# A change to a kernel

A Trainium2 kernel in raw Bass. Each change is traced through the code before it is run; then its result is given, and at the end why.

## The inputs

From the reference program:

~~~python
kernel_name = 'mk_perceiver_d1_seqx_r4_7192e1'
~~~

The reference program's inputs, by name, type and shape:

~~~text
x: float32 [8, 64, 256]
ctx_1024: float32 [8, 1601, 256]
L0_xattn_Wq: float32 [256, 256]
L0_xattn_bq: float32 [256]
L0_xattn_Wk: float32 [256, 256]
L0_xattn_bk: float32 [256]
L0_xattn_Wv: float32 [256, 256]
L0_xattn_bv: float32 [256]
L0_xattn_Wo: float32 [256, 256]
L0_xattn_bo: float32 [256]
L0_attn_Wq: float32 [256, 256]
L0_attn_bq: float32 [256]
L0_attn_Wk: float32 [256, 256]
L0_attn_bk: float32 [256]
L0_attn_Wv: float32 [256, 256]
L0_attn_bv: float32 [256]
L0_ffn_centroids: float32 [8, 256]
L0_ffn_routing_bias: float32 [8]
L0_ffn_Wfc_r: float32 [8, 1024, 256]
L0_ffn_Wproj_r: float32 [8, 256, 1024]
L0_ffn_Wfc_sh: float32 [2, 1024, 256]
L0_ffn_Wproj_sh: float32 [2, 256, 1024]
~~~

## The kernel

This version passes the check below. Parts that the changes do not touch are left out, as marked.

~~~python
from contextlib import ExitStack
import concourse.bass as bass
from concourse import mybir
ALU = mybir.AluOpType
ACT = mybir.ActivationFunctionType
AX_X = mybir.AxisListType.X
F32 = mybir.dt.float32
F32R = mybir.dt.float32r
U32 = mybir.dt.uint32
P = 128
D = 256
C = D // P
B, SQ, KV = 8, 64, 1601
T = B // 2
N = B * SQ
F = 1024
J = F // P
SHARED, ROUTED, TOP = 2, 8, 2
KT = -(-KV // P)
KREM = KV - (KT - 1) * P
BANK = 512
SCH = -(-KV // BANK)
TG = -(-KT // 4)
# ... lines 24 to 27 left out
OVER = (TOP * N - ROUTED) // P
SLOTS = ROUTED + OVER
DIRECT = 2
RING = 4
LEAD = 3
HALF = N // 2
UNITS = 2 * SHARED * J
TAIL = 2
XWQT, XWKT, XWVT, XWO, AWQ, AWK, AWVT = range(7)
XBQ, XBK, XBV, ABQ, ABK, CENT = range(6)
NCOLS = CENT + ROUTED
WARM = 10
def scols(ch):
    return slice(ch * BANK, min(KV, (ch + 1) * BANK))
def plan():
    order = []
    def having(first, *names):
        return [(name, first) for name in names] if first >= 0 else []
    for t in range(T - 1):
        c, late = t - 1, t - 2
        order += [("T", t, 0), *having(late, "probT"), ("T", t, 1), *having(c, "mixT"), ("T", t, 2),
                  *having(late, "z"), ("T", t, 3), *having(c, "proj"), *having(late, "norm3"), *having(c, "norm2")]
        if t == 0:
            order += [("bias_folds", ), ("W", t, 0, 4)]
# ... lines 52 to 58 stand in the diff
              ("W", t, 2, 4), ("split", 1), ("split", 2), ("split", 3), ("split", 4), ("W", t, 4, 8), ("xn2T", c),
              ("W", t, 8, 9), ("xn3T", late), ("W", t, 9, 12), ("split", 5), ("xl", late), ("W", t, 12, KT),
              ("tq", c), ("v", c), ("mixT", t), ("sc", c), ("hid", 0), ("split", 6), ("proj", t), ("route", 0),
              ("hid", 1), ("route", 1), ("split", 7), ("norm2", t), ("split", 8), ("split", 9), ("exp2", c),
              ("feat", 0), ("feat", 1), ("hid", 2), ("hid", 3), ("xn2T", t), ("probT", c), ("hid", 4), ("feat", 2),
              ("tq", t), ("down", 0), ("sc", t), ("z", c), ("feat", 3), ("hid", 5), ("hid", 6), ("v", t), ("exp2", t),
              ("down", 1), ("norm3", c), ("feat", 4), ("probT", t), ("down", 2), ("xn3T", c), ("z", t), ("down", 3),
              ("hid", 7), ("feat", 5), ("down", 4), ("norm3", t), ("feat", 6), ("xl", c), ("feat", 7), ("down", 5),
              ("xn3T", t), ("xl", t), ("down", 6), ("route", 2), ("route", 3), ("rz", ), ("hid", 8), ("sigmoid", ),
              ("top2", ), ("indices", ), ("hid", 9), ("down", 7), ("hot", ), ("hid", 10), ("feat", 8), ("feat", 9),
              ("hid", 11), ("down", 8), ("choices", ), ("gap", ), ("down", 9), ("hid", 12), ("rank", ), ("feat", 10),
              ("feat", 11), ("place", ), ("feat", 12), ("hid", 13), ("hid", 14), ("down", 10), ("down", 11),
              ("place_experts", ), ("hid", 15), ("place_rows", ), ("feat", 13), ("feat", 14), ("hid", 16),
              ("gates", ), ("down", 12), ("place_tokens", ), ("split", 10), ("split", 11), ("down", 13),
              ("split", 12), ("feat", 15), ("feat", 16), ("hid", 17), ("down", 14), ("feat", 17), ("split", 13),
              ("split", 14), ("hid", 18), ("hid", 19), ("down", 15), ("hid", 20), ("down", 16), ("down", 17),
# ... lines 75 to 81 left out
def build(nc, x_d, ctx_d, ctx_rest_d, ctxT_start_d, ctxT_rest_d, squares_d, cols_d, rows_d, experts_d, out_d, slot_x_d, results_d):
    with ExitStack() as whole:
        def sb(name, shape, dt=F32, stack=whole):
            return stack.enter_context(nc.sbuf_tensor(name, shape, dt))
# ... lines 86 to 91 left out
        ones = sb("ones", [P, P])
# ... lines 93 to 96 left out
        cols = sb("cols", [P, C, NCOLS])
        rows = sb("rows", [P, 2 * D + ROUTED])
        vecs = sb("vecs", [P, 2 * C])
        xs = sb("xs", [P, T, D])
        xn = sb("xn", [P, T, D + 2])
        xT = sb("xT", [P, C, N])
        xh = sb("xh", [P, C, N], F32R)
        xl = sb("xl", [P, C, N], F32R)
# ... lines 105 to 126 left out
        before = sb("before", [P, T, ROUTED])
# ... lines 128 to 132 left out
        after = sb("after", [P, OVER, ROUTED])
# ... lines 134 to 142 left out
        hraw = sb("hraw", [P, LEAD, HALF])
        hhi = sb("hhi", [P, LEAD, HALF], F32R)
        hlo = sb("hlo", [P, LEAD, HALF], F32R)
        slot_notes = sb("slot_notes", [P, SLOTS, 2])
        result_row = sb("result_row", [P, SLOTS], U32)
        token_of = sb("token_of", [P, 2, DIRECT])
        with ExitStack() as phase1:
            sb("room_for_expert0", [P, J, STEP_W], F32, phase1)
            ctx, ctxT = [None, None], [None, None]
            for i in range(2):
                ctx[i] = sb(f"ctx{i}", [P, 2, KT, D], F32, phase1)
                ctxT[i] = (sb(f"ctxT{i}_start", [P, 2, C, 2 * BANK], F32, phase1),
                           sb(f"ctxT{i}_rest", [P, 2, C, KV - 2 * BANK], F32, phase1))
            squares = sb("squares", [P, 7, C, D + 1], F32, phase1)
# ... lines 157 to 159 left out
            bcast = sb("bcast", [P, 3, C, P], F32, phase1)
            wrow = sb("wrow", [P, 2, D + 1], F32, phase1)
            product = sb("product", [P, D], F32, phase1)
            qT = sb("qT", [P, C, N], F32, phase1)
            prob = sb("prob", [P, KV], F32, phase1)
            probT = sb("probT", [P, KT, P], F32, phase1)
            mix = sb("mix", [P, D], F32, phase1)
            mixT = sb("mixT", [P, C, P], F32, phase1)
            xn2T = sb("xn2T", [P, C, P], F32, phase1)
            tq = sb("tq", [P, C, P], F32, phase1)
            v2 = sb("v2", [P, D], F32, phase1)
# ... lines 171 to 183 left out
        last_hi = sb("last_hi", [P, DIRECT, D], F32R)
        last_lo = sb("last_lo", [P, DIRECT, D], F32R)
# ... lines 186 to 198 left out
        token_no = sb("token_no", [P, N])
        places = sb("places", [P, DIRECT, N], F32R)
        xrow = sb("xrow", [P, RING, D + 2])
        second = sb("second", [P, T, D + 2])
        psum = whole.enter_context(nc.psum_tensor("psum", [P, 8 * BANK], F32))
        def bank(b, lo=0, n=BANK):
            return psum[:, b * BANK + lo:b * BANK + lo + n]
        PT = 4
        PO = 6
# ... lines 208 to 211 left out
        LATE_BANKS = (PO, 3, CHAIN, PT + 1)
        x_in, query_squares_in, squares_in, cols_in, rows_in = (
            sem("x_in"), sem("query_squares_in"), sem("squares_in"), sem("cols_in"), sem("rows_in"))
# ... lines 215 to 219 left out
        consts = sem("consts")
        pool_own, dve_own = sem("pool_own"), sem("dve_own")
        bcast_ready, warm_ready = sem("bcast_ready"), sem("warm_ready")
        fold_ps, fold_act, fold_dve = sem("fold_ps"), sem("fold_act"), sem("fold_dve")
# ... lines 224 to 248 left out
        results_zeroed, places_ready, combined_ps = sem("results_zeroed"), sem("places_ready"), sem("combined_ps")
        last_hi_ready, last_lo_ready = sem("last_hi_ready"), sem("last_lo_ready")
# ... lines 251 to 253 left out
            sem("slot_down_ps"), sem("y_rows_ready"), sem("y_rows_out"))
        slot_hhi_ready, slot_hlo_ready, dhi_ready, dlo_ready = (
            sem("slot_hhi_ready"), sem("slot_hlo_ready"), sem("dhi_ready"), sem("dlo_ready"))
        picked_in = [sem(f"picked{k}_in") for k in range(TOP)]
        y_ready, y_out = sem("y_ready"), sem("y_out")
        x3_ready = sem("x3_ready")
        H_BANKS, TAIL_BANKS = (0, 1, 4), (7, 5)
        SHARED_BANK = 2
        SLOT_OUT_BANKS, SLOT_X_BANK = (4, 6), 5
        ROUTE_BANK, RANK_BANK = 6, 7
        ORDER = plan()
        NORMS = {item: 2 + n for n, item in enumerate(item for item in ORDER if item[0] in ("proj", "z"))}
        def unit_at(n):
            return n // (2 * J), n % J, (n // J) % 2
        def hidden_bank(n):
            return H_BANKS[n % LEAD] if n < UNITS - TAIL else TAIL_BANKS[n - (UNITS - TAIL)]
# ... lines 270 to 276 stand in the diff
                    sp.wait_ge(scores_ps, SCH * (t - 1))
                for half, part in enumerate((ctxT_start_d, ctxT_rest_d)):
                    sp.dma_start(ctxT[t % 2][half][:, :, :, :], part[t]).then_inc(ctxT_in[t % 2][half], 16)
            def load_ctx(t):
                if t >= 2:
                    sp.wait_ge(pv_ps, t - 1)
                sp.dma_start(ctx[t % 2][:, :, 0:KT - 1, :], ctx_d[t]).then_inc(ctx_in[t % 2], 16)
                sp.dma_start(ctx[t % 2][0:KREM, :, KT - 1, :], ctx_rest_d[t]).then_inc(ctx_rest_in[t % 2], 16)
            load_ctxT(0)
            sp.dma_start(squares[:, 2:7], squares_d[:, 2:7]).then_inc(squares_in, 16)
            load_ctx(0)
            load_ctxT(1)
            sp.dma_start(rows[:, :], rows_d.partition_broadcast(P)).then_inc(rows_in, 16)
            for t in range(1, T - 1):
                load_ctxT(t + 1)
                load_ctx(t)
            load_ctx(T - 1)
            sp.dma_start(raw[0][:, :, :], experts_d[0]).then_inc(raw_in[0], 16)
            sp.wait_ge(pv_ps, T - 1)
            sp.wait_ge(scores_ps, SCH * (T - 1))
            sp.dma_start(raw[1][:, :, :], experts_d[1]).then_inc(raw_in[1], 16)
            sp.wait_ge(consts, 7)
            sp.dma_start(slot_x_d.rearrange("(s p) d -> p s d", p=P),
                         empty_row[:, :].unsqueeze(1).to_broadcast([P, SLOTS, D + 2])).then_inc(slots_zeroed, 16)
            sp.dma_start(results_d[0:TOP * N].rearrange("(s p) d -> p s d", p=P),
                         empty_row[:, 0:D].unsqueeze(1).to_broadcast([P, TOP * T, D])).then_inc(results_zeroed, 16)
            def load(b, expert):
                sp.dma_start(ring[b][:, :, :], experts_d[bass.ds(expert + SHARED, 1)].rearrange("e p j w -> p (e j) w")
                             ).then_inc(ring_in[b], 16)
            sp.wait_ge(pv_ps, T)
            load(2, 2)
            load(3, 3)
            sp.wait_ge(wlo_ready, J)
            load(0, 0)
            sp.wait_ge(wlo_ready, 2 * J)
            load(1, 1)
            slots_x = slot_x_d.rearrange("(s p) d -> p s d", p=P)
            def load_rows(b, slot):
                sp.dma_start(xrow[:, b, :], slots_x[:, bass.ds(slot, 1), :].rearrange("p s d -> p (s d)")
                             ).then_inc(xrow_in[b], 16)
            sp.wait_ge(scattered, 16 * TOP * T)
            for b in range(RING):
                load_rows(b, b)
            sp.wait_ge(expert_ready, 1)
            def feed(b, slot):
                expert = sp.value_load(expert_of[0:1, bass.ds(slot, 1)], min_val=0, max_val=ROUTED - 1)
                sp.wait_ge(noted, slot - RING + 1)
                load_rows(b, slot)
                sp.wait_ge(slot_hidden_ps, 2 * (slot - RING) + 2)
                sp.wait_ge(dlo_ready, 2 * (slot - RING) + 2)
                load(b, expert)
            with sp.Fori(1, SLOTS // RING) as turn:
                for b in range(RING):
                    feed(b, turn * RING + b)
            for b in range(SLOTS % RING):
                feed(b, SLOTS - SLOTS % RING + b)
            sp.wait_ge(y_rows_out, 16 * (SLOTS - DIRECT))
# ... lines 334 to 344 stand in the diff
            def link(ins):
                own[0] += 1
                ins.then_inc(pool_own, 1)
                pool.wait_ge(pool_own, own[0])
            pool.memset(neghalf[:, :], -0.5).then_inc(consts, 1)
            link(pool.memset(ident[:, :], 0.0))
            pool.affine_select(out=ident[:, :], in_=ident[:, :], compare_op=ALU.not_equal, fill=1.0, base=0,
                               pattern=[[-1, P]], channel_multiplier=1).then_inc(consts, 1)
            pool.memset(ones[:, :], 1.0).then_inc(consts, 1)
            link(pool.memset(mask[:, :], 0.0))
            link(pool.affine_select(out=mask[:, :], in_=mask[:, :], compare_op=ALU.is_ge, fill=MASKED, base=0,
                                    pattern=[[-1, P]], channel_multiplier=1))
            pool.memset(mask[SQ:P, 0:SQ], MASKED).then_inc(consts, 1)
            pool.wait_ge(consts, 4)
            link(pool.memset(tri[:, :], 1.0))
            pool.affine_select(out=tri[:, :], in_=tri[:, :], compare_op=ALU.is_ge, fill=0.0, base=-1,
                               pattern=[[1, P]], channel_multiplier=-1).then_inc(consts, 1)
            link(pool.memset(empty_row[:, :], 0.0))
            pool.iota(empty_row[:, D:D + 1], pattern=[[0, 1]], base=TOP * N, channel_multiplier=1,
                      allow_small_or_imprecise_dtypes=True).then_inc(consts, 1)
            pool.wait_ge(consts, 6)
# ... lines 366 to 375 left out
            pool.iota(iota8[:, :, :], pattern=[[0, T], [1, ROUTED]], base=0, channel_multiplier=0,
                      allow_small_or_imprecise_dtypes=True).then_inc(consts, 1)
            pool.wait_ge(consts, 7)
            pool.wait_ge(var_ready, 1)
            pool.tensor_tensor(rstd[:, :], veps[:, :], neghalf[:, :], ALU.pow).then_inc(rstd_ready, 1)
            for what, *args in ORDER:
                if what in ("proj", "z"):
# ... lines 383 to 387 left out
            link(pool.iota(token_no[:, :], pattern=[[1, N]], base=0, channel_multiplier=0,
                           allow_small_or_imprecise_dtypes=True))
            pool.iota(second[:, :, D], pattern=[[P, T]], base=N, channel_multiplier=1,
# ... lines 391 to 398 left out
            for k, rows_k in enumerate((xn, second)):
# ... lines 400 to 403 left out
            for t in range(T):
                pool.tensor_tensor(xs[:, t, :], xs[:, t, :], xn[:, t, 0:D], ALU.add).then_inc(x3_ready, 1)
            def place_last(n):
                slot = SLOTS - DIRECT + n
                pool.wait_ge(noted, slot + 1)
                number = slot_notes[:, slot, 0:1]
                link(pool.tensor_scalar(token_of[:, 0, n:n + 1], number, N - 0.5, float(N), ALU.is_gt, ALU.mult))
# ... lines 411 to 414 left out
            for slot in range(SLOTS - DIRECT):
                if slot == SLOTS - DIRECT - 1:
# ... lines 417 to 427 left out
        def _(pe):
            def mm(out, lhsT, rhs, first, last):
                return pe.matmul(out, lhsT, rhs, start=first, stop=last)
            def fold(b, left, right):
                for m in range(C):
                    for k in range(C):
                        ins = mm(bank(b, m * D, D), squares[:, left, k, m * P:(m + 1) * P],
                                 squares[:, right, k, 0:D], k == 0, k == C - 1)
                ins.then_inc(fold_ps, 1)
            def fold_vec(b, at, left, col):
                for m in range(C):
                    for k in range(C):
                        ins = mm(bank(b, at + m, 1), squares[:, left, k, m * P:(m + 1) * P],
                                 cols[:, k, col:col + 1], k == 0, k == C - 1)
                return ins
            def fold_row(b, spread, right):
                for k in range(C):
                    ins = mm(bank(b, 0, D + 1), bcast[:, spread, k, :], squares[:, right, k, :], k == 0, k == C - 1)
# ... lines 446 to 449 left out
            pe.wait_ge(query_squares_in, 16)
            fold(0, XWQT, XWKT)
            pe.wait_ge(cols_in, 16)
            fold_vec(1, D + 1, XWKT, XBQ)
            pe.wait_ge(bcast_ready, 1)
            fold_row(1, 0, XWQT).then_inc(fold_ps, 1)
            pe.wait_ge(consts, 7)
# ... lines 457 to 464 left out
            for t in range(T):
                pe.wait_ge(xT_sb, t // 2 + 1)
                tok = slice(t * P, (t + 1) * P)
                for m in range(C):
                    for k in range(C):
                        ins = mm(bank(PO + t // 2, (t % 2) * D + m * P, P), aq[:, k, m * P:(m + 1) * P],
# ... lines 471 to 473 left out
            def scores(t, ch):
                if t % 2 == 0 and ch == 0:
                    pe.wait_ge(q_sb, t // 2 + 1)
                if t == 0 and ch == 0:
                    pe.wait_ge(fold_act, 1)
                    pe.wait_ge(fold_dve, 1)
# ... lines 480 to 490 left out
            def transpose_probs(t, g):
# ... lines 492 to 503 left out
                for k in range(4 * g, min(4 * g + 4, KT)):
                    r = P if k < KT - 1 else KREM
# ... lines 506 to 508 left out
            def weigh(t, k0, k1):
                if k0 == 0:
                    pe.wait_ge(ctx_in[t % 2], 16 * (t // 2 + 1))
                    if t == 0:
                        pe.wait_ge(fold_dve, 2)
# ... lines 514 to 519 left out
                for k in range(k0, k1):
                    r = P if k < KT - 1 else KREM
                    if k == KT - 1:
                        pe.wait_ge(ctx_rest_in[t % 2], 16 * (t // 2 + 1))
                    for b in range(2):
                        ins = mm(bank(PO, 0, D)[b * SQ:(b + 1) * SQ, :], probT[0:r, k, b * SQ:(b + 1) * SQ],
                                 ctx[t % 2][0:r, b, k, :], k == 0, k == KT - 1)
                if k1 == KT:
                    ins.then_inc(pv_ps, 1)
            def chain_mixT(t):
                pe.wait_ge(mix_ready, t + 1)
                if t == 0:
                    pe.wait_ge(fold_dve, 4)
                if 1 <= t < T - 1:
                    pe.wait_ge(sm_ready, t)
                for c in range(C):
                    ins = pe.transpose(bank(chain_bank(t), c * P, P), mix[:, c * P:(c + 1) * P], ident[:, :])
                ins.then_inc(mixT_ps, 1)
            def chain_proj(t):
# ... lines 539 to 541 left out
                for c in range(C):
                    ins = mm(bank(chain_bank(t), 0, D), mixT[:, c, :], wvo[:, c, :], c == 0, c == C - 1)
# ... lines 544 to 563 left out
            def chain_v(t):
# ... lines 565 to 568 left out
                for c in range(C):
                    ins = mm(bank(V_BANKS[t], 0, D), xn2T[:, c, :], squares[:, AWVT, c, 0:D], c == 0, c == C - 1)
# ... lines 571 to 577 left out
            def chain_z(t):
                pe.wait_ge(prob2T_sb, t + 1)
                mm(bank(LATE_BANKS[t], 0, D), prob2T[:, :], v2[:, :], True, True).then_inc(z_ps, 1)
# ... lines 581 to 588 left out
            for m in range(C):
                for k in range(C):
                    ins = mm(bank(PT, m * D, D), squares[:, XWVT, k, m * P:(m + 1) * P],
                             squares[:, XWO, k, 0:D], k == 0, k == C - 1)
            ins.then_inc(fold_ps, 1)
            for m in range(C):
                for k in range(C):
                    ins = mm(bank(PT + 1, m * D, D), squares[:, AWQ, k, m * P:(m + 1) * P],
                             squares[:, AWK, k, 0:D], k == 0, k == C - 1)
            ins.then_inc(fold_ps, 1)
            pe.wait_ge(q_sb, 2)
            pe.wait_ge(bcast_ready, 2)
            for k in range(C):
                ins = mm(bank(PO, 0, D), bcast[:, 1, k, :], squares[:, XWO, k, 0:D], k == 0, k == C - 1)
            ins.then_inc(fold_ps, 1)
            pe.wait_ge(fold_act, 3)
            def bias_folds():
                fold_vec(CHAIN, D + 1, AWK, ABQ)
                pe.wait_ge(bcast_ready, 3)
                fold_row(CHAIN, 2, AWQ).then_inc(fold_ps, 1)
            def route(t):
                pe.wait_ge(xn3T_sb, t + 1)
                for c in range(C):
                    ins = mm(bank(ROUTE_BANK, t * ROUTED, ROUTED), xT[:, c, t * P:(t + 1) * P],
                             cols[:, c, CENT:CENT + ROUTED], c == 0, c == C - 1)
                ins.then_inc(route_ps, 1)
            def ranks():
# ... lines 616 to 618 left out
                mm(bank(RANK_BANK, 0, T * ROUTED), ones[:, :], before[:, :, :].rearrange("p t e -> p (t e)"),
                   False, True)
                mm(bank(RANK_BANK, T * ROUTED, ROUTED), ones[:, :], total[:, :], True, True).then_inc(rank_ps, 1)
            def hidden(n, tok):
# ... lines 623 to 625 left out
                for c in range(C):
                    for p, (wp, xp) in enumerate(parts):
# ... lines 628 to 630 left out
            def unit_down(n):
                e, j, half = unit_at(n)
                for p, (hp, wp) in enumerate(((hhi, 0), (hhi, 1), (hlo, 0))):
# ... lines 634 to 637 left out
                    for tile in range(2):
                        first = (e, j, p, tile) == (0, 0, 0, 0)
                        ins = pe.matmul(bank(SHARED_BANK + half, tile * D, D),
# ... lines 641 to 644 left out
            def unit_hidden(n):
# ... lines 646 to 650 left out
                hidden(n, slice(half * HALF, (half + 1) * HALF))
# ... lines 652 to 656 left out
            mine = {"T": transpose_probs, "bias_folds": bias_folds, "S": scores, "W": weigh, "mixT": chain_mixT, "proj": chain_proj,
# ... lines 658 to 660 left out
            for what, *args in ORDER:
                if what in mine:
                    mine[what](*args)
# ... lines 664 to 673 left out
            def slot_down(slot, b, half):
# ... lines 675 to 678 left out
                for j in range(4 * half, 4 * half + 4):
                    h = slice((j % 4) * P, (j % 4 + 1) * P)
                    for p, (hp, wp) in enumerate(((slot_hhi, dhi), (slot_hhi, dlo), (slot_hlo, dhi))):
# ... lines 682 to 685 left out
            def combine(n, tiles):
                pe.wait_ge(places_ready, n + 1)
                for part, ready in ((last_hi, last_hi_ready), (last_lo, last_lo_ready)):
                    pe.wait_ge(ready, n + 1)
                    for t in tiles:
                        ins = pe.matmul(bank(SHARED_BANK + t // 2, (t % 2) * D, D),
                                        places[:, n, t * P:(t + 1) * P], part[:, n, :],
                                        start=False, stop=n == DIRECT - 1 and part is last_lo, skip_group_check=True)
                ins.then_inc(combined_ps, 1)
            def slot_step(slot, b, n, last=False):
# ... lines 696 to 700 left out
                if not last:
                    slot_start(slot + 1, after, n_after)
                else:
                    unit_hidden(UNITS - 2)
                    combine(0, range(T))
                slot_down(slot, b, 1)
            pe.wait_ge(gelu_done, UNITS - TAIL)
            slot_start(0, 0, 1)
            with pe.Fori(0, SLOTS // RING) as turn:
                for b in range(RING):
                    slot_step(turn * RING + b, b, turn + 1)
            for b in range(SLOTS % RING):
                slot = SLOTS - SLOTS % RING + b
                slot_step(slot, b, SLOTS // RING + 1, last=slot == SLOTS - 1)
            unit_hidden(UNITS - 1)
# ... lines 716 to 725 stand in the diff
            for h in range(2):
                act.wait_ge(xT_ps, h + 1)
                act.activation(xT[:, :, 2 * h * P:2 * (h + 1) * P].rearrange("p c (t n) -> p t c n", t=2),
                               bank(PT + h).rearrange("p (t c n) -> p t c n", t=2, c=C), ACT.Copy
                               ).then_inc(xT_sb, 1)
            act.wait_ge(fold_dve, 1)
            for h in range(2):
                act.wait_ge(q_ps, h + 1)
                for c in range(C):
                    ins = act.activation(qT[:, c, 2 * h * P:2 * (h + 1) * P].rearrange("p (t n) -> p t n", t=2),
                                         bank(PO + h).rearrange("p (t c n) -> p t c n", t=2, c=C)[:, :, c, :],
                                         ACT.Identity, bias=vecs[:, c:c + 1])
                ins.then_inc(q_sb, 1)
            def exps(t, ch):
                act.wait_ge(nb_ready, t + 1)
# ... lines 741 to 743 left out
            def probT_copy(t, g):
# ... lines 745 to 747 left out
                if g == TG - 1:
                    ins = act.activation(probT[0:KREM, KT - 1, :], bank(PT + g % 2, 0, P)[0:KREM, :], ACT.Copy)
                else:
                    ins = act.activation(probT[:, 4 * g:4 * g + 4, :].rearrange("p k n -> p (k n)"),
                                         bank(PT + g % 2), ACT.Copy)
                ins.then_inc(probT_act, 1)
            def xn2T_copy(t):
                act.wait_ge(xn2T_ps, t + 1)
                act.activation(xn2T[:, :, :].rearrange("p c n -> p (c n)"), bank(chain_bank(t), 0, D), ACT.Copy
                               ).then_inc(xn2T_sb, 1)
            def tq_copy(t):
                act.wait_ge(tq_ps, t + 1)
                if t == 0:
                    act.wait_ge(fold_dve, 3)
# ... lines 762 to 768 left out
            def prob2T_copy(t):
                act.wait_ge(prob2T_ps, t + 1)
                act.activation(prob2T[:, :], bank(LATE_BANKS[t], 0, P), ACT.Copy).then_inc(prob2T_sb, 1)
            def xn3T_copy(t):
                tok = slice(t * P, (t + 1) * P)
                act.wait_ge(xn3T_ps, t + 1)
                act.activation(xT[:, :, tok], bank(LATE_BANKS[t], 0, D).rearrange("p (c n) -> p c n", c=C), ACT.Copy
                               ).then_inc(xn3T_sb, 1)
                act.wait_ge(xn3T_sb, t + 1)
                act.activation(xh[:, :, tok], xT[:, :, tok], ACT.Copy).then_inc(xh_ready, 1)
            def split_high(j, w):
                act.activation(parted[w][:, j, 0, :], raw[w][:, j, :], ACT.Copy).then_inc(whi_ready, 1)
# ... lines 781 to 789 left out
            def stage(n):
# ... lines 791 to 793 left out
                act.activation(hraw[:, n % LEAD, :], bank(hidden_bank(n), 0, HALF), ACT.Gelu).then_inc(gelu_done, 1)
# ... lines 795 to 797 left out
                act.activation(hhi[:, n % LEAD, :], hraw[:, n % LEAD, :], ACT.Copy).then_inc(hhi_ready, 1)
            def route():
                act.wait_ge(rz_ready, 2)
                act.activation(sg[:, :, :, :].rearrange("p a t e -> p (a t e)"),
                               rz[:, :, :, :].rearrange("p a t e -> p (a t e)"), ACT.Exp, scale=-1.0
                               ).then_inc(sig_ready, 1)
            def gates():
                act.wait_ge(gap_ready, 1)
                act.activation(gap[:, :], gap[:, :], ACT.Tanh, scale=0.5).then_inc(tanh_done, 1)
            def split_down(b, half):
                steps = slice(4 * half, 4 * half + 4)
                act.activation(dhi[b % 2][:, steps, :], ring[b][:, steps, C * P:STEP_W], ACT.Copy
# ... lines 810 to 816 left out
            act.activation(wvo[:, :, :].rearrange("p c d -> p (c d)"), bank(PT), ACT.Copy).then_inc(fold_act, 1)
            act.wait_ge(fold_ps, 4)
            act.activation(a2[:, :, :].rearrange("p c d -> p (c d)"), bank(PT + 1), ACT.Copy, scale=SCALE
                           ).then_inc(fold_act, 1)
            mine = {"T": probT_copy, "exp": exps, "xn2T": xn2T_copy, "tq": tq_copy, "exp2": exp2,
# ... lines 822 to 824 left out
            for what, *args in ORDER:
                if what in mine:
                    mine[what](*args)
            def slot_features(slot, half):
# ... lines 829 to 831 left out
                act.activation(slot_hhi[:, half, :], slot_h[:, half, :], ACT.Copy).then_inc(slot_hhi_ready, 1)
            def last_high(n, b):
                slot = SLOTS - DIRECT + n
                act.wait_ge(slot_down_ps, slot + 1)
                act.wait_ge(noted, slot + 1)
                act.activation(last_hi[:, n, :], bank(SLOT_OUT_BANKS[b % 2], 0, D), ACT.Copy,
                               scale=slot_notes[:, slot, 1:2]).then_inc(last_hi_ready, 1)
# ... lines 839 to 850 left out
            for b in range(SLOTS % RING):
# ... lines 852 to 855 left out
                if b >= SLOTS % RING - DIRECT:
                    last_high(slot - (SLOTS - DIRECT), b)
            stage(UNITS - 1)
        @block.vector
        def _(dve):
            own = [0]
            def link(ins):
                own[0] += 1
                ins.then_inc(dve_own, 1)
                dve.wait_ge(dve_own, own[0])
            def stats_of(t):
                link(dve.bn_stats(stats[:, t, :], xs[:, t, :]))
                link(dve.bn_aggr(mv[:, t, :], stats[:, t, :]))
                dve.tensor_scalar(veps[:, t:t + 1], mv[:, t, 1:2], EPS, None, ALU.add).then_inc(var_ready, 1)
            def norm(t, ready):
                dve.wait_ge(rstd_ready, ready)
                return dve.tensor_scalar(xn[:, t, 0:D], xs[:, t, :], mv[:, t, 0:1], rstd[:, t:t + 1],
                                         ALU.subtract, ALU.mult)
            def q_dot_bk(out, t, attention):
                return dve.tensor_tensor_reduce(product[:, :], xn[:, t, 0:D], wrow[:, attention, 0:D], 1.0,
                                                wrow[:, attention, D:D + 1], ALU.mult, ALU.add, out)
            dve.memset(sm[:, :], 0.0).then_inc(warm_ready, 1)
            dve.wait_ge(x_in, 16)
            for t in range(T):
                ins = dve.bn_stats(stats[:, t, :], xs[:, t, :])
            link(ins)
            for t in range(T):
                ins = dve.bn_aggr(mv[:, t, :], stats[:, t, :])
# ... lines 884 to 895 stand in the diff
                                  ALU.subtract, ALU.mult).then_inc(xn1_ready, 1)
            dve.wait_ge(fold_ps, 2)
            dve.tensor_scalar(wrow[:, 0, :], bank(1, 0, D + 1), SCALE, None, ALU.mult)
            dve.tensor_scalar(vecs[:, 0:C], bank(1, D + 1, C), SCALE, None, ALU.mult).then_inc(fold_dve, 1)
# ... lines 900 to 907 stand in the diff
                if ch == SCH - 1:
                    link(ins)
                    link(dve.tensor_reduce(small[:, 0:1], cmax[:, :], AX_X, ALU.max))
                    link(dve.tensor_tensor(small[:, 1:2], small[:, 0:1], cq[:, t:t + 1], ALU.add))
                    if t >= 1:
                        dve.wait_ge(exp_done, SCH * t)
                    dve.tensor_tensor(nb[:, :], cq[:, t:t + 1], small[:, 1:2], ALU.subtract).then_inc(nb_ready, 1)
# ... lines 915 to 930 stand in the diff
                    dve.wait_ge(probT_ps, TG * t + g + 1)
                    dve.tensor_copy(probT[:, 4 * g:4 * g + 4, :].rearrange("p k n -> p (k n)"),
                                    bank(PT + g % 2)).then_inc(probT_dve, 1)
            def mix_scale(t):
                dve.wait_ge(exp_done, SCH * (t + 1))
                link(dve.tensor_reduce(small[:, 2:3], lsum[:, t % 2, :], AX_X, ALU.add))
                link(dve.reciprocal(linv[:, 0:1], small[:, 2:3]))
                dve.wait_ge(pv_ps, t + 1)
                dve.tensor_scalar(mix[:, :], bank(PO, 0, D), linv[:, 0:1], None, ALU.mult).then_inc(mix_ready, 1)
            def mixT_copy(t):
                dve.wait_ge(mixT_ps, t + 1)
                dve.tensor_copy(mixT[:, :, :].rearrange("p c n -> p (c n)"), bank(chain_bank(t), 0, D)
                                ).then_inc(mixT_sb, 1)
            def x1_add(t):
                dve.wait_ge(proj_ps, t + 1)
                dve.tensor_tensor(xs[:, t, :], bank(chain_bank(t), 0, D), xs[:, t, :], ALU.add).then_inc(x1_ready, 1)
            def norm2(t):
                norm(t, NORMS["proj", t]).then_inc(xn2_ready, 1)
            def c2_dot(t):
                dve.wait_ge(xn2_ready, t + 1)
                dve.wait_ge(fold_dve, 4)
                q_dot_bk(c2[:, :], t, 1).then_inc(c2_sb, 1)
            def softmax2(t):
                dve.wait_ge(sc2_ps, t + 1)
                dve.wait_ge(c2_sb, t + 1)
                dve.tensor_tensor(sm[:, :], bank(chain_bank(t), 0, P), mask[:, :], ALU.add).then_inc(sm_ready, 1)
                dve.wait_ge(sm_ready, t + 1)
                link(dve.tensor_reduce(small2[:, 0:1], sm[:, :], AX_X, ALU.max))
                link(dve.tensor_tensor(small2[:, 1:2], small2[:, 0:1], c2[:, :], ALU.add))
                dve.tensor_tensor(nb2[:, :], c2[:, :], small2[:, 1:2], ALU.subtract).then_inc(nb2_ready, 1)
            def v_copy(t):
                dve.wait_ge(v_ps, t + 1)
                dve.tensor_tensor(v2[:, :], bank(V_BANKS[t], 0, D), rows[:, D:2 * D], ALU.add).then_inc(v_sb, 1)
            def x2_add(t):
# ... lines 965 to 967 left out
                dve.scalar_tensor_tensor(xs[:, t, :], bank(LATE_BANKS[t], 0, D), linv[:, 1:2], xs[:, t, :],
                                         ALU.mult, ALU.add).then_inc(x2_ready, 1)
# ... lines 970 to 978 left out
            def x1_stats(t):
# ... lines 980 to 982 left out
            def weigh(t, k0, k1):
                if k1 == KT:
# ... lines 985 to 993 left out
            def route():
# ... lines 995 to 997 left out
                dve.tensor_tensor(rz[:, 1, :, :], z,
                                  rows[:, 2 * D:2 * D + ROUTED].unsqueeze(1).to_broadcast([P, T, ROUTED]),
                                  ALU.add).then_inc(rz_ready, 1)
            def top2():
                dve.wait_ge(sig_ready, 1)
                sgf = sg[:, :, :, :].rearrange("p a t e -> p (a t e)")
                link(dve.tensor_scalar(sgf, sgf, 1.0, None, ALU.add))
# ... lines 1005 to 1018 left out
            def choices():
                link(dve.tensor_tensor(chosen[:, :, :], hot[:, 0, :, :], hot[:, 1, :, :], ALU.add))
                for t in range(1, T):
                    link(dve.tensor_tensor(before[:, t, :], before[:, t - 1, :], chosen[:, t - 1, :], ALU.add))
                dve.tensor_tensor(total[:, :], before[:, T - 1, :], chosen[:, T - 1, :], ALU.add
                                  ).then_inc(chosen_ready, 1)
            def place():
# ... lines 1026 to 1029 left out
                for most in (2 * P, 3 * P):
                    link(dve.scalar_tensor_tensor(over[:, 0, :], count[:, :], most + 0.5, over[:, 0, :],
                                                  ALU.is_gt, ALU.add))
            def place_experts():
                link(dve.tensor_tensor_scan(over[:, 1, :], ones8[:, :], over[:, 0, :], 0.0, ALU.mult, ALU.add))
                link(dve.tensor_tensor(over[:, 2, :], over[:, 1, :], over[:, 0, :], ALU.subtract))
                link(dve.tensor_scalar(base[:, 0, :], over[:, 2, :], ROUTED - 1.0, float(P), ALU.add, ALU.mult))
                link(dve.tensor_tensor(base[:, 1, :], iota128[:, :], base[:, 0, :], ALU.subtract))
            def place_rows():
                link(dve.tensor_scalar(first[:, :, :], rank[:, :, :], P - 0.5, None, ALU.is_lt))
                link(dve.tensor_tensor(first[:, :, :], first[:, :, :],
                                       base[:, 1, :].unsqueeze(1).to_broadcast([P, T, ROUTED]), ALU.mult))
                link(dve.tensor_tensor(row[:, :, :], rank[:, :, :],
                                       base[:, 0, :].unsqueeze(1).to_broadcast([P, T, ROUTED]), ALU.add))
                link(dve.tensor_tensor(row[:, :, :], row[:, :, :], first[:, :, :], ALU.add))
            def place_tokens():
                for k in range(TOP):
                    ins = dve.tensor_tensor(gat[:, k, :, :], hot[:, k, :, :], row[:, :, :], ALU.mult)
                link(ins)
                link(dve.tensor_reduce(rows_of_f[:, :, :], gat[:, :, :, :], AX_X, ALU.add))
                dve.tensor_copy(rows_of[:, :, :], rows_of_f[:, :, :]).then_inc(rows_of_ready, 1)
            def tables():
                link(dve.tensor_tensor(after[:, :, :], over[:, 1, :].unsqueeze(1).to_broadcast([P, OVER, ROUTED]),
                                       over_no[:, :, :], ALU.is_le))
                link(dve.tensor_reduce(expert_f[:, ROUTED:SLOTS], after[:, :, :], AX_X, ALU.add))
# ... lines 1055 to 1057 left out
            def gap_of():
                for k in range(TOP):
                    ins = dve.tensor_tensor(gat[:, k, :, :], hot[:, k, :, :], sg[:, 0, :, :], ALU.mult)
                link(ins)
                link(dve.tensor_reduce(g2[:, :, :], gat[:, :, :, :], AX_X, ALU.add))
                dve.tensor_tensor(gap[:, :], g2[:, 0, :], g2[:, 1, :], ALU.subtract).then_inc(gap_ready, 1)
            def gates():
                dve.wait_ge(tanh_done, 1)
                for k, rows_k in enumerate((xn, second)):
                    ins = dve.tensor_scalar(rows_k[:, :, D + 1], gap[:, :], 0.5 - k, 0.5, ALU.mult, ALU.add)
                ins.then_inc(notes_ready, 1)
            def rows_copy(slot, b):
                dve.wait_ge(xrowT_ps, slot + 1)
                dve.tensor_copy(xrowT[:, :, :].rearrange("p c n -> p (c n)"), bank(SLOT_X_BANK, 0, D)
                                ).then_inc(xrowT_sb, 1)
                dve.tensor_copy(slot_notes[:, bass.ds(slot, 1), :].rearrange("p s n -> p (s n)"), xrow[:, b, D:D + 2]
                                ).then_inc(noted, 1)
            def split_down(slot, b, half):
                steps = slice(4 * half, 4 * half + 4)
# ... lines 1077 to 1083 stand in the diff
                    "feat": stage, "rz": route, "top2": top2,
                    "indices": indices, "hot": mark, "choices": choices, "place": place,
                    "place_experts": place_experts, "place_rows": place_rows, "place_tokens": place_tokens,
                    "tables": tables, "gap": gap_of, "gates": gates,
                    "slot_rows": lambda: rows_copy(0, 0), "slot_down": lambda half: split_down(0, 0, half)}
            for what, *args in ORDER:
                if what in mine:
                    mine[what](*args)
            def low_features(slot, half):
                dve.wait_ge(slot_hhi_ready, 2 * slot + half + 1)
                dve.tensor_tensor(slot_hlo[:, half, :], slot_h[:, half, :], slot_hhi[:, half, :].bitcast(F32),
                                  ALU.subtract).then_inc(slot_hlo_ready, 1)
            def add_picked(k):
                dve.wait_ge(x3_ready, T)
                dve.wait_ge(picked_in[k], 16)
                link(dve.tensor_tensor(xs[:, :, :], xs[:, :, :], picked[:, k, :, :], ALU.add))
            def last_low(n, b):
                slot = SLOTS - DIRECT + n
                dve.wait_ge(last_hi_ready, n + 1)
                dve.wait_ge(noted, slot + 1)
                dve.scalar_tensor_tensor(last_lo[:, n, :], bank(SLOT_OUT_BANKS[b % 2], 0, D), slot_notes[:, slot, 1:2],
                                         last_hi[:, n, :].bitcast(F32), ALU.mult, ALU.subtract
                                         ).then_inc(last_lo_ready, 1)
            def slot_step(slot, b, direct=None):
                last = direct == DIRECT - 1
# ... lines 1109 to 1119 left out
                    last_low(direct, b)
                else:
                    dve.wait_ge(slot_down_ps, slot + 1)
                    dve.wait_ge(noted, slot + 1)
                    dve.tensor_scalar(y_rows[:, bass.ds(slot, 1), :].rearrange("p s d -> p (s d)"),
                                      bank(SLOT_OUT_BANKS[b % 2], 0, D),
                                      slot_notes[:, bass.ds(slot, 1), 1:2].rearrange("p s n -> p (s n)"), None,
                                      ALU.mult).then_inc(y_rows_ready, 1)
                if not last:
                    split_down(slot + 1, (b + 1) % RING, 1)
            dve.memset(c2[:, :], 0.0).then_inc(y_rows_ready, 2)
            low_features(0, 0)
            with dve.Fori(0, SLOTS // RING) as turn:
                for b in range(RING):
                    slot_step(turn * RING + b, b)
            for b in range(SLOTS % RING):
# ... lines 1136 to 1145 stand in the diff
    from concourse import mybir as mb
    from concourse.bass_utils import run_bass_kernel_spmd
    a = {k: np.asarray(v) for k, v in inputs.items()}
    def up(w):
        return w.reshape(-1, J, P, C, P).transpose(0, 4, 1, 3, 2).reshape(-1, P, J, C * P)
    def down(w):
        return w.reshape(-1, D, J, P).transpose(0, 3, 2, 1)
    squares = np.stack([a["L0_xattn_Wq"].T, a["L0_xattn_Wk"].T, a["L0_xattn_Wv"].T, a["L0_xattn_Wo"],
                        a["L0_attn_Wq"], a["L0_attn_Wk"], a["L0_attn_Wv"].T])
    beside = np.stack([a["L0_xattn_bq"], a["L0_xattn_bk"], a["L0_xattn_bv"], a["L0_xattn_bo"],
                       a["L0_attn_bq"], a["L0_attn_bk"], a["L0_attn_bv"]])
    squares = np.concatenate([squares, beside[:, :, None]], axis=2)
    ctx = a["ctx_1024"].reshape(T, 2, KV, D)
# ... lines 1159 to 1165 stand in the diff
        "ctxT_rest_dram": ctxT[..., 2 * BANK:],
        "squares_dram": squares.reshape(7, C, P, D + 1).transpose(2, 0, 1, 3),
        "cols_dram": np.concatenate([np.stack([a["L0_xattn_bq"], a["L0_xattn_bk"], a["L0_xattn_bv"],
                                               a["L0_attn_bq"], a["L0_attn_bk"]]),
                                     a["L0_ffn_centroids"]]).T,
        "rows_dram": np.concatenate([a["L0_xattn_bo"], a["L0_attn_bv"], a["L0_ffn_routing_bias"]]),
        "experts_dram": np.concatenate([
            np.concatenate([up(a["L0_ffn_Wfc_sh"]), down(a["L0_ffn_Wproj_sh"])], axis=3),
            np.concatenate([up(a["L0_ffn_Wfc_r"]), down(a["L0_ffn_Wproj_r"])], axis=3)]),
    }
    arrays = {k: np.ascontiguousarray(v) for k, v in arrays.items()}
    nc = bacc.Bacc("TRN2", target_bir_lowering=False, num_devices=1)
    args = [nc.dram_tensor(k, v.shape, mb.dt.from_np(v.dtype), kind="ExternalInput").ap() for k, v in arrays.items()]
    out = nc.dram_tensor("out_dram", (N, D), mb.dt.float32, kind="ExternalOutput").ap()
    slot_x = nc.dram_tensor("slot_x_dram", (SLOTS * P, D + 2), mb.dt.float32, kind="Internal").ap()
    results = nc.dram_tensor("results_dram", (TOP * N + SLOTS * P, D), mb.dt.float32, kind="Internal").ap()
    build(nc, *args, out, slot_x, results)
    r = run_bass_kernel_spmd(nc, [arrays], core_ids=[0])
    return r.results[0]["out_dram"].reshape(B, SQ, D)
~~~

## The check

Each version is built for the chip and then run in the instruction-level simulator with its race detector on. The run must end, and the outputs must be finite and agree with the reference within bounds. A version can fail by a data race, a semaphore race, a deadlock, NaN or inf, wrong values, a read of memory that it has not written, or a refusal by the build. The simulator fills memory that was never written with NaN and refuses most reads of bytes that still belong to an earlier tile.

## Change 1, to the kernel above

~~~diff
--- before.py
+++ after.py
@@ -52,7 +52,7 @@
         order += [("S", t + 1, 0), ("S", t + 1, 1), *having(c, "xn2T"), *having(late, "xn3T", "xl"),
                   ("S", t + 1, 2), *having(c, "tq"), ("S", t + 1, 3), ("exp", t + 1, 0), ("exp", t + 1, 1),
                   *([("W", t, 0, 3)] if t else []), *having(c, "sc", "v", "exp2"),
-                  ("exp", t + 1, 2), ("exp", t + 1, 3), ("W", t, 3 if t else 4, KT)]
+                  ("exp", t + 1, 2), ("exp", t + 1, 3), *([] if t else [("x_bias", )]), ("W", t, 3 if t else 4, KT)]
     t, c, late = T - 1, T - 2, T - 3
     order += [("T", t, 0), ("T", t, 1), ("probT", late), ("mixT", c), ("T", t, 2), ("z", late), ("T", t, 3),
               ("proj", c), ("W", t, 0, 1), ("split", 0), ("norm3", late), ("W", t, 1, 2), ("norm2", c),
@@ -270,7 +270,7 @@
         block = whole.enter_context(nc.Block())
         @block.sync
         def _(sp):
-            sp.dma_start(squares[:, 0:2], squares_d[:, 0:2]).then_inc(query_squares_in, 16)
+            sp.dma_start(xs[:, :, :], x_d).then_inc(x_in, 16)
             sp.dma_start(cols[:, :, :], cols_d.rearrange("(c p) n -> p c n", p=P)).then_inc(cols_in, 16)
             def load_ctxT(t):
                 if t >= 2:
@@ -334,11 +334,11 @@
             results = results_d[0:TOP * N].rearrange("(k t p) d -> p k t d", k=TOP, p=P)
             for k in range(TOP):
                 sp.dma_start(picked[:, k, :, :], results[:, k, :, :]).then_inc(picked_in[k], 16)
-            for half in range(2):
-                sp.wait_ge(y_ready, half + 1)
-                sp.dma_start(out_d[half * HALF:(half + 1) * HALF, :].rearrange("(t p) d -> p t d", p=P),
-                             xs[:, 2 * half:2 * half + 2, :]).then_inc(y_out, 16)
-            sp.wait_ge(y_out, 16 * 2)
+            for n, (start, stop) in enumerate(((0, 2), (2, 3), (3, 4))):
+                sp.wait_ge(y_ready, n + 1)
+                sp.dma_start(out_d[start * P:stop * P, :].rearrange("(t p) d -> p t d", p=P),
+                             xs[:, start:stop, :]).then_inc(y_out, 16)
+            sp.wait_ge(y_out, 16 * 3)
         @block.gpsimd
         def _(pool):
             own = [0]
@@ -716,10 +716,17 @@
             unit_down(UNITS - 2)
             combine(1, range(2))
             unit_down(UNITS - 1)
-            combine(1, range(2, T))
+            combine(1, (2, ))
+            combine(1, (3, ))
         @block.scalar
         def _(act):
-            act.dma_start(xs[:, :, :], x_d.rearrange("(t p) d -> p t d", p=P)).then_inc(x_in, 16)
+            act.dma_start(squares[:, 0:2], squares_d[:, 0:2]).then_inc(query_squares_in, 16)
+            act.wait_ge(consts, 7)
+            act.wait_ge(cols_in, 16)
+            for n, col in enumerate((XBK, XBV, ABK)):
+                for c in range(C):
+                    ins = act.activation(bcast[:, n, c, :], ones[:, :], ACT.Copy, scale=cols[:, c, col:col + 1])
+                ins.then_inc(bcast_ready, 1)
             act.wait_ge(fold_ps, 1)
             act.activation(aq[:, :, :].rearrange("p c d -> p (c d)"), bank(0), ACT.Copy, scale=SCALE
                            ).then_inc(fold_act, 1)
@@ -884,12 +891,6 @@
             link(ins)
             dve.tensor_scalar(veps[:, :], mv[:, :, 1], EPS, None, ALU.add).then_inc(var_ready, 1)
             dve.wait_ge(consts, 7)
-            dve.wait_ge(cols_in, 16)
-            def spread(n, col):
-                for c in range(C):
-                    ins = dve.tensor_scalar(bcast[:, n, c, :], ones[:, :], cols[:, c, col:col + 1], None, ALU.mult)
-                ins.then_inc(bcast_ready, 1)
-            spread(0, XBK)
             dve.wait_ge(rstd_ready, 1)
             for t in range(T):
                 dve.tensor_scalar(xn[:, t, 0:D], xs[:, t, :], mv[:, t, 0:1], rstd[:, t:t + 1],
@@ -900,8 +901,6 @@
             dve.wait_ge(fold_dve, 1)
             for t in range(T):
                 link(q_dot_bk(cq[:, t:t + 1], t, 0))
-            spread(1, XBV)
-            spread(2, ABK)
             def max_chunk(t, ch):
                 dve.wait_ge(scores_ps, SCH * t + ch + 1)
                 ins = dve.tensor_reduce(cmax[:, ch:ch + 1], psum[:, scols(ch)], AX_X, ALU.max)
@@ -915,16 +914,17 @@
             for ch in range(SCH):
                 max_chunk(0, ch)
             dve.wait_ge(fold_ps, 5)
-            dve.tensor_copy(mix[:, :], bank(PO, 0, D)).then_inc(fold_dve, 1)
+            dve.tensor_copy(v2[:, :], bank(PO, 0, D)).then_inc(fold_dve, 1)
             def bias_folds():
                 dve.wait_ge(fold_ps, 6)
                 dve.tensor_scalar(vecs[:, C:2 * C], bank(CHAIN, D + 1, C), SCALE, None, ALU.mult).then_inc(fold_dve, 1)
                 dve.tensor_scalar(wrow[:, 1, :], bank(CHAIN, 0, D + 1), SCALE, None, ALU.mult).then_inc(fold_dve, 1)
+            def x_bias():
                 dve.wait_ge(fold_dve, 2)
                 dve.wait_ge(rows_in, 16)
-                link(dve.tensor_tensor(mix[:, :], mix[:, :], rows[:, 0:D], ALU.add))
+                link(dve.tensor_tensor(v2[:, :], v2[:, :], rows[:, 0:D], ALU.add))
                 for t in range(T):
-                    ins = dve.tensor_tensor(xs[:, t, :], xs[:, t, :], mix[:, :], ALU.add)
+                    ins = dve.tensor_tensor(xs[:, t, :], xs[:, t, :], v2[:, :], ALU.add)
                 link(ins)
             def probT_copy(t, g):
                 if g == 1:
@@ -1077,7 +1077,7 @@
                 dve.wait_ge(dhi_ready, 2 * slot + half + 1)
                 dve.tensor_tensor(dlo[b % 2][:, steps, :], ring[b][:, steps, C * P:STEP_W],
                                   dhi[b % 2][:, steps, :].bitcast(F32), ALU.subtract).then_inc(dlo_ready, 1)
-            mine = {"T": probT_copy, "bias_folds": bias_folds, "S": max_chunk, "W": weigh, "mixT": mixT_copy, "proj": x1_stats,
+            mine = {"T": probT_copy, "bias_folds": bias_folds, "x_bias": x_bias, "S": max_chunk, "W": weigh, "mixT": mixT_copy, "proj": x1_stats,
                     "norm2": norm2, "norm3": norm3,
                     "tq": c2_dot, "sc": softmax2, "v": v_copy, "z": x2_add, "xl": split_x,
                     "split": lambda q: split_low(q, q % J, q // J % 2),
@@ -1136,10 +1136,11 @@
                 slot = SLOTS - SLOTS % RING + b
                 slot_step(slot, b, slot - (SLOTS - DIRECT) if slot >= SLOTS - DIRECT else None)
             stage(UNITS - 1)
-            for half in range(2):
-                dve.wait_ge(combined_ps, DIRECT - 1 + half + 1)
-                flat = xs[:, 2 * half:2 * half + 2, :].rearrange("p t d -> p (t d)")
-                dve.tensor_tensor(flat, bank(SHARED_BANK + half), flat, ALU.add).then_inc(y_ready, 1)
+            for n, tiles in enumerate(((0, 1), (2, ), (3, ))):
+                dve.wait_ge(combined_ps, DIRECT + n)
+                flat = xs[:, tiles[0]:tiles[-1] + 1, :].rearrange("p t d -> p (t d)")
+                dve.tensor_tensor(flat, bank(SHARED_BANK + tiles[0] // 2, tiles[0] % 2 * D, len(tiles) * D), flat, ALU.add
+                                  ).then_inc(y_ready, 1)
 def kernel(**inputs):
     import numpy as np
     import concourse.bacc as bacc
@@ -1159,7 +1160,7 @@
     whole = (KT - 1) * P
     ctxT = ctx.reshape(T, 2, KV, C, P).transpose(0, 4, 1, 3, 2)
     arrays = {
-        "x_in_dram": a["x"].reshape(N, D),
+        "x_in_dram": a["x"].reshape(T, P, D).transpose(1, 0, 2),
         "ctx_dram": ctx[:, :, :whole].reshape(T, 2, KT - 1, P, D).transpose(0, 3, 1, 2, 4),
         "ctx_rest_dram": ctx[:, :, whole:].transpose(0, 2, 1, 3),
         "ctxT_start_dram": ctxT[..., :2 * BANK],
~~~

### Trace

1. Hunks in order.
- plan: item `("x_bias",)` added at t = 0, after `("exp", 1, 3)` and before `("W", 0, 4, KT)`.
- SP: the first DMA becomes the `xs` load (`x_in`), from a host-transposed `x_d`.
- SP tail: three stores (tiles 0-1, 2, 3), gated by `y_ready` 1, 2, 3; final wait `y_out` 48.
- PE tail: `combine(1, range(2, T))` splits into `combine(1, (2,))` and `combine(1, (3,))`; `combined_ps`, bank `SHARED_BANK + 1` = 3.
- ACT head: issues the `squares[:, 0:2]` load, then writes `bcast[:, 0..2]` from `ones` and `cols`; `bcast_ready`, `consts`, `cols_in`.
- DVE: `spread` and the `cols_in` wait removed.
- DVE: the bias row is staged in `v2` in place of `mix`; bank PO, `fold_dve`.
- DVE: the second half of `bias_folds` becomes `x_bias`; `v2`, `xs`, `rows`.
- `mine` gains `x_bias`.
- DVE tail: three adds from banks 2, 3, 3; `combined_ps`, `y_ready`.
- Host: `x` laid out as [P, T, D].

2. The `x` load. Old: `x_d.rearrange("(t p) d -> p t d")` gave element [p, t] = row t·128 + p. New: `reshape(T, P, D).transpose(1, 0, 2)` gives the same element, made contiguous. Shapes [128, 4, 256] match `xs`. `x_in` and `query_squares_in` each keep a single DMA and their waits at 16.

3. `bcast` on ACT. Reads: `ones` is written by `pool.memset(ones[:, :], 1.0).then_inc(consts, 1)`, the third increment, and `act.wait_ge(consts, 7)` covers it; `cols` is covered by `act.wait_ge(cols_in, 16)`. n = 0, 1, 2 maps to XBK, XBV, ABK, as `spread(0, XBK)`, `spread(1, XBV)`, `spread(2, ABK)` did. Is Copy with a pointer scale accepted? `last_high` builds `ACT.Copy, scale=slot_notes[:, slot, 1:2]`, a [128, 1] fp32 SBUF operand like `cols[:, c, col:col + 1]`, and the Trainium skill's "ScalarE: Activation LUTs" allows per-partition pointer scales. All three `bcast_ready` increments come from ACT, and PE waits for 1, 2, 3 before each use. Deadlock? Pool reaches `consts` = 7 before its first foreign printed wait, `var_ready`, so ACT proceeds; lines 366 to 375 are left out.

4. The removed `dve.wait_ge(cols_in, 16)`. No printed DVE line reads `cols` after the change. DVE keeps `consts` 7.

5. `x_bias` placement. Order at t = 0: T(0,0..3), bias_folds, W(0,0,4), S(1,0..3), exp(1,0..3), x_bias, W(0,4,13). c = -1 at t = 0, so `having(c, "sc", "v", "exp2")` is empty; `v_copy(0)` first appears at t = 1, on the same DVE queue, after `x_bias` has ended with `link(ins)`. The earlier copy into `v2` is covered by `dve.wait_ge(fold_dve, 2)`. `x1_add(0)` comes at t = 1, also after the link. PE reads `v2` only in `chain_z`, after `v_copy`. `mix` no longer needs the seed: `mix_scale` writes `mix[:, :]` whole before `chain_mixT` waits `mix_ready`. `fold_dve` counts are unchanged: 2 at the copy, 3 and 4 in `bias_folds`. `rows_in` stays with the `rows` read, so the move is sound.

6. `combined_ps` counts. `combine(0, range(T))` gives 1, `combine(1, range(2))` gives 2, tile 2 gives 3, tile 3 gives 4. DVE waits `DIRECT + n` = 2, 3, 4. SP waits `y_ready` 1, 2, 3 and stores rows 0:256, 256:384, 384:512; `y_out` reaches 48. Every wait can be met.

7. Addresses of the tail adds.
- n = 0: `bank(2, 0, 512)`, `xs[:, 0:2]`.
- n = 1: `bank(2 + 1, 0, 256)`, bank 3 columns 0:256, `xs[:, 2:3]`.
- n = 2: `bank(3, 256, 256)`, `xs[:, 3:4]`.
These match the matmul targets `bank(SHARED_BANK + t // 2, (t % 2) * D, D)`. `unit_at(31)` gives half = (31 // 8) % 2 = 1, so `unit_down(UNITS - 1)` writes bank 3 and precedes both new combines on PE; per the Trainium skill's "TensorE: Matmul & The Clock Gate", matmuls finish in program order, so increment 3 covers it. All matmuls have `start=False`, so no written-bits are cleared. Values are right if timing is safe.

8. Do PE and DVE meet in bank 3? After increment 3, DVE runs the n = 1 add, reading bank 3 columns 0:256 on all 128 partitions. PE goes straight to `combine(1, (3,))`. Its waits are `pe.wait_ge(places_ready, n + 1)` and `pe.wait_ge(ready, n + 1)` with n = 1, all already passed in `combine(1, range(2))`. It then issues two matmuls into `bank(3, 256, 256)`, 128 output partitions. No PE line waits on `y_ready` or any semaphore raised by the n = 1 add, and DVE waits only for 3, not 4. The Trainium skill's "PSUM — Partial Sum Buffer" states that a TensorE write and a VectorE read in one bank and quadrant collide even at disjoint columns, and that guarding must be by bank, not address. Old code read bank 3 only after `combined_ps` = 3, raised after both tiles 2 and 3, while the half = 0 read of bank 2 overlapped only writes to bank 3. The new code has a DVE read and a PE write of bank 3 with nothing ordering them, on every schedule: a PSUM bank conflict.

9. Remaining places. The n = 0 add reads bank 2 while PE writes bank 3 only; different banks. The three stores read `xs` tiles already finished by their `y_ready` value, and the later adds write other tiles. Three DMAs share `y_out`, but only the full 48 is awaited. No new SBUF or PSUM space. Both matmuls of the split carry `stop` as before with `skip_group_check=True`.

10. Weighing. Steps 2 to 7 and 9 close on printed lines. The one fault is step 8: `dve.tensor_tensor(flat, bank(3, 0, 256), ...)` against the matmuls into `bank(3, 256, 256)`, unordered by any semaphore. It lies at the end of the run, and nothing earlier is expected to fail first. The residual doubt is a detector that compares addresses only, under which disjoint columns would pass. The forecast is a data race by bank conflict.

Verdict before the run: it fails with a data race (chance of passing: 14 in 100).

### Result

The version failed with a data race.

~~~text
PsumBankConflict: PSUM bank conflict (core 0): DVE READ(psum) and the earlier PE WRITE(psum) both use PSUM bank 3, partitions 0-31, and nothing orders them: the earlier instruction is PE instruction #1393 and engine DVE is only synchronized with PE instructions through #1391.
Prior Instruction I-2033 :  PE Matmult wait:S[last_lo_ready]>=2 out=[dt.float32@psum_set+1792:[[4096, 128], [1, 256]]] in=[dt.float32r@last_lo_set+256:[[512, 128], [1, 256]], dt.float32r@places_set+896:[[1024, 128], [1, 128]]] start_tensor_calc=False stop_tensor_calc=True tile_size=(128, 128) tile_position=(0, 0)  update:S[combined_ps]++1
Current Instruction I-3213 : DVE TensorTensor wait:S[combined_ps]>=3 out=[dt.float32@xs_set+512:[[1024, 128], [1, 256]]] in=[dt.float32@psum_set+1536:[[4096, 128], [1, 256]], dt.float32@xs_set+512:[[1024, 128], [1, 256]]] op=AluOpType.add  update:S[y_ready]++1
~~~

## Trying a fix

Step 8 found it. I-3213, the n = 1 add, waits combined_ps >= 3 and reads psum+1536; I-2033 is tile 3's last_lo matmul at psum+1792, also bank 3, whose increment is the fourth. The add must wait for 4.

~~~diff
--- before.py
+++ after.py
@@ -1138,5 +1138,5 @@
             stage(UNITS - 1)
             for n, tiles in enumerate(((0, 1), (2, ), (3, ))):
-                dve.wait_ge(combined_ps, DIRECT + n)
+                dve.wait_ge(combined_ps, DIRECT + min(2 * n, 2))
                 flat = xs[:, tiles[0]:tiles[-1] + 1, :].rearrange("p t d -> p (t d)")
                 dve.tensor_tensor(flat, bank(SHARED_BANK + tiles[0] // 2, tiles[0] % 2 * D, len(tiles) * D), flat, ALU.add
~~~

The waits become 2, 4, 4, and PE raises combined_ps exactly four times, so both reads of bank 3 follow its last matmul and no deadlock arises. Bank 2 is still read after 2, when only bank 3 is written. The three adds and stores stay separate, with y_ready and y_out unchanged. No space is added. The remaining risk is a later fault in the three stores that this stop hid, which looks small. Chance of passing: 94 in 100.

The patched version passed the check.

The run confirms that with waits of 2, 4, 4 the conflict is gone and no later fault appears; the patched version was not run on a chip. The patch cures the fault, since both reads of bank 3 now follow its last matmul. It gives up the overlap of tile 2's add with tile 3's matmuls, so nothing waits for the third increment any more. The separate adds and stores remain. The try's "The add must wait for 4" is too strict: the two accesses need an order, and a `pe.wait_ge(y_ready, 2)` before `combine(1, (3, ))` would give one too (not run).

## Why change 1 failed

The rule is in the Trainium skill's "PSUM — Partial Sum Buffer": two engines in one bank and quadrant collide even at disjoint columns. Before the change, `combine(1, range(2, T))` raised its count once, after both tiles, so the wait of the second half's add was for PE's last write to that bank.

A chip would be harmed whenever the accesses overlap in time: that page reports `PSUM_COLLISION`, status 1004 and wrong read data (not run on a chip).

The trace in hindsight. The forecast was right. Step 8 decided it, from the counts of step 6 and the addresses of step 7.

Step 9 is false in "Both matmuls of the split carry `stop`": the split issues four matmuls, and only the two with `part is last_lo` carry it.

Step 7's "All matmuls have `start=False`" is printed only for `combine`; the flags of `unit_down` are left out. Step 3's deadlock check also rested on left-out Pool lines, and step 5 placed `x1_add(0)` although no call of `x1_add` is printed. Step 10's "Steps 2 to 7 and 9 close on printed lines" is therefore false.

The result settles step 10's doubt: for these two accesses, by two engines in PSUM, the detector compares banks, not addresses. The patched version keeps the changes of steps 2 to 5, which clears them in the simulator only. It also keeps the split combine, the three adds and the three stores, and passes with them.

To carry over. When a group of matmuls is split so that a reader can start earlier, work out the PSUM bank of each piece. If a later piece writes the bank being read, in the same 32-partition quadrant, the two must be ordered even at disjoint columns: the reader waits for that piece, or that piece waits for the reader.
